# A change to a kernel

A Trainium2 kernel in raw Bass. Each change is traced through the code before it is run; then its result is given, and at the end why.

## The inputs

From the reference program:

~~~python
kernel_name = 'mk_adaln_d2_jaxref_r8_30acf8'
~~~

The reference program's inputs, by name, type and shape:

~~~text
L0_attn_x: float32 [4, 512, 256]
L0_attn_Wq: float32 [256, 256]
L0_attn_Wk: float32 [256, 256]
L0_attn_Wv: float32 [256, 256]
L0_attn_Wo: float32 [256, 256]
L0_attn_bo: float32 [256]
L0_ffn_w_gate: float32 [1024, 256]
L0_ffn_w_up: float32 [1024, 256]
L0_ffn_w_down: float32 [256, 1024]
L0_c: float32 [4, 256]
L0_wmod: float32 [256, 1536]
L1_attn_Wq: float32 [1024, 256]
L1_attn_Wkv: float32 [2048, 256]
L1_attn_q_scale: float32 [128]
L1_attn_k_scale: float32 [128]
L1_attn_Wg: float32 [8, 256]
L1_attn_bg: float32 [8]
L1_attn_Wo: float32 [256, 1024]
L1_ffn_router_w: float32 [8, 256]
L1_ffn_gate_up_proj: float32 [8, 256, 1024]
L1_ffn_down_proj: float32 [8, 512, 256]
L1_ffn_shared_gate_w: float32 [256, 512]
L1_ffn_shared_up_w: float32 [256, 512]
L1_ffn_shared_down_w: float32 [512, 256]
L1_c: float32 [4, 256]
L1_wmod: float32 [256, 1536]
~~~

## The kernel

This version passes the check below. Parts that the changes do not touch are left out, as marked.

~~~python
from contextlib import ExitStack
import concourse.bass as bass
from concourse import mybir
ALU = mybir.AluOpType
ACT = mybir.ActivationFunctionType
AX_X = mybir.AxisListType.X
F32 = mybir.dt.float32
BF16 = mybir.dt.bfloat16
I32 = mybir.dt.int32
P = 128
B, S, E = 4, 512, 256
NT = S // P
TILES = B * NT
KE = E // P
H0, D0 = 16, 16
HG = H0 // 2
F0 = 1024
H1, D1 = 8, 128
INNER = H1 * D1
WIN = 64
NEXP, FE = 8, 512
# ... lines 22 to 24 left out
Q_PARTS = [0, 0, 1, 1, 0, 2]
K_PARTS = [0, 1, 0, 1, 2, 0]
BIAS_ROW = 16 * len(Q_PARTS)
MAX_ROW = BIAS_ROW + 3
STACK = MAX_ROW + 3
KM_W = [S - P * kt for kt in range(NT)]
KM_OFF = [0, 512, 1024, 896]
KM = sum(KM_W)
def program(nc, x_d, cT_d, wmod0_d, wmod1_d, wq0_d, wk0_d, wv0_d, wo0_d, bo_d, wgate_d, wup_d, wdown_d,
# ... lines 34 to 37 left out
    with ExitStack() as ctx:
# ... lines 39 to 42 left out
        x_all = sb("x_all", [P, TILES * E])
        xhat = sb("xhat", [P, NT, E])
        hT = sb("hT", [P, KE, S])
        gates_bc = sb("gates_bc", [P, 24, E])
        modT = sb("modT", [P, 2, 12, B])
        ident = sb("ident", [P, P])
        identb = sb("identb", [P, P], BF16)
        maskq = sb("maskq", [P, P], BF16)
        maskk = sb("maskk", [P, P], BF16)
        maskw = sb("maskw", [P, WIN + P], BF16)
        before = sb("before", [P, P], BF16)
# ... lines 54 to 63 left out
        qscale = sb("qscale", [P, 1])
        kscale = sb("kscale", [P, 1])
        scT = sb("scT", [P, 2, KE, B])
        cT = sb("cT", [P, 2, KE, B])
        small = sb("small", [P, 256])
        AR = 30720
        arena = sb("arena", [P, AR])
        def ar(off, n):
            return arena[:, off:off + n]
        o = 0
        qst = ar(o, 4096).bitcast(BF16).rearrange("p (h n) -> p h n", h=H0); o += 4096
        kst = ar(o, 4096).bitcast(BF16).rearrange("p (h n) -> p h n", h=H0); o += 4096
        parts = ar(o, 3072).bitcast(BF16).rearrange("p (i a n) -> p i a n", i=4, a=3); o += 3072
# ... lines 77 to 79 left out
        ctx0 = ar(o, 1024).rearrange("p (t e) -> p t e", t=NT); o += 1024
        ctxT = ar(o, 1024).rearrange("p (c n) -> p c n", c=KE); o += 1024
        oTs = ar(o, 1024).rearrange("p (i n) -> p i n", i=2); o += 1024
        gabo = ar(o, 1024).rearrange("p (b e) -> p b e", b=B); o += 1024
        rowmax = ar(o, 64).rearrange("p (h t) -> p h t", h=H0); o += 64
        rden = ar(o, 32).rearrange("p (i n) -> p i n", i=2); o += 32
        mres = ar(o, 256).rearrange("p (g n) -> p g n", g=2); o += 256
        mparts = ar(o, 384).bitcast(BF16).rearrange("p (g a n) -> p g a n", g=2, a=3); o += 384
        assert o <= AR
# ... lines 89 to 97 stand in the diff
        o = 0
        qT1 = ar(o, 4096).rearrange("p (h n) -> p h n", h=H1); o += 4096
        kT1 = ar(o, 4096).rearrange("p (h n) -> p h n", h=H1); o += 4096
        v1 = ar(o, 4096).rearrange("p (t n) -> p t n", t=NT); o += 4096
        qn = ar(o, 2048).rearrange("p (i n) -> p i n", i=2); o += 2048
        sq = ar(o, 2048).rearrange("p (i n) -> p i n", i=2); o += 2048
# ... lines 104 to 118 left out
        w0 = [wa(512 * i, 512).rearrange("p (c n) -> p c n", c=KE) for i in range(4)]
        wgate = wa(2048, 2048).rearrange("p (c n) -> p c n", c=KE)
        wup = wa(4096, 2048).rearrange("p (c n) -> p c n", c=KE)
        wdown = wa(6144, 2048).rearrange("p (f n) -> p f n", f=8)
# ... lines 123 to 137 left out
        wg1 = sb("wg1", [P, KE, H1])
        negbg = sb("negbg", [P, 1])
        router = sb("router", [P, KE, NEXP])
# ... lines 141 to 160 left out
        ps = ctx.enter_context(nc.psum_tensor("ps", [P, 8, 512], F32))
        ps_flat = ps[:, :, :].rearrange("p b n -> p (b n)")
        def banks(i, n=2):
            return ps_flat[:, 512 * i:512 * (i + n)]
# ... lines 165 to 173 stand in the diff
        b_xT b_h b_g b_u b_sg b_gt b_o b_tmp b_x
        c_xT c_h c_gr c_gx c_gp c_ge c_g1 c_gate c_p c_sq c_ss c_rk0 c_rk c_qn c_qT c_qe c_v c_ve c_s c_mx c_e c_ri c_pn
# ... lines 176 to 179 left out
        identb_d, maskq_d, maskk_d, maskw_d, before_d, kaug_d = (
# ... lines 181 to 183 left out
        x_rows = x_d.rearrange("b (t p) e -> p b t e", p=P)
        out_rows = out_d.rearrange("b (t p) e -> p (b t) e", p=P)
        def chunks(w):
# ... lines 187 to 215 stand in the diff
                    sp.wait_ge(s["a_p3"], 4 * b + i + 1)
# ... lines 217 to 236 stand in the diff
            sp.dma_start(wkv1, chunks(wkv1_d)).then_inc(s["in_w1"], 16)
            sp.dma_start(wo1, chunks(wo1_d)).then_inc(s["in_w1"], 16)
            sp.wait_ge(s["b_x"], 1 + TILES)
            sp.dma_start(shg, chunks(sg_d)).then_inc(s["in_sh"], 16)
            sp.dma_start(shu, chunks(su_d)).then_inc(s["in_sh"], 16)
            sp.dma_start(shd, chunks(sd_d)).then_inc(s["in_sh"], 16)
            for dst, src in ((r_thr, thr_d), (r_iota, iota_d), (r_incl, incl_d), (r_w8, w8_d)):
                sp.dma_start(dst, src).then_inc(s["in_rt"], 16)
# ... lines 245 to 262 left out
        def _(pool):
            gp = nc.gpsimd
            def ln_pool(n):
                pool.wait_ge(s["ln_var"], n + 1)
                gp.tensor_tensor(rstd[:, :], vareps[:, :], minus_half[:, 0:NT], ALU.pow).then_inc(s["ln_rstd"], 1)
            gp.memset(minus_half[:, :], -0.5).then_inc(s["pre_pool"], 1)
            gp.memset(zero_rows, 0.0).then_inc(s["zero_done"], 1)
# ... lines 270 to 304 stand in the diff
            for i in range(2):
                gp.memset(pr1[:, i, :, 0:WIN], 0.0).then_inc(s["preset"], 1)
# ... lines 307 to 338 left out
        def _(act):
            ac = nc.scalar
            def h_out(n_b, xT_sem, h_sem, layer, shift, scale):
                for c in range(KE):
                    act.wait_ge(xT_sem, KE * n_b + c + 1)
                    ac.activation(hT[:, c, :], ps[:, c, :], ACT.Identity,
                                  bias=modT[:, layer, shift + c, bass.ds(n_b, 1)],
                                  scale=modT[:, layer, scale + c, bass.ds(n_b, 1)]).then_inc(h_sem, 1)
            def ffn_act(b, nf, sgbuf, k):
                for f in range(nf):
                    act.wait_ge(s[k + "_g"], nf * b + f + 1)
                    if f >= 2:
                        act.wait_ge(s[k + "_gt"], nf * b + f - 1)
                    ac.activation(sgbuf[:, f % 2, :], ps[:, 2 + 2 * (f % 3), :], ACT.Silu).then_inc(s[k + "_sg"], 1)
# ... lines 353 to 397 stand in the diff
                act.wait_ge(s["c_gr"], b + 1)
                ac.activation(qn[0:H1, 1, 0:S], ps[0:H1, 0, :], ACT.Exp, bias=negbg[0:H1, 0:1], scale=-1.0)\
                    .then_inc(s["c_gx"], 1)
                def qk_out(u):
                    act.wait_ge(s["c_qT"], 2 * NT * b + u + 1)
                    dst, sc = (qT1, qscale) if u % 2 == 0 else (kT1, kscale)
# ... lines 404 to 437 left out
            def d_part(b):
                act.wait_ge(s["d_h"], b + 1)
                ac.copy(h_all[:, bass.ds(b * (NT * E), NT * E)], hs.rearrange("p t e -> p (t e)"))\
                    .then_inc(s["d_hc"], 1)
                for c in range(KE):
                    act.wait_ge(s["d_yT"], KE * b + c + 1)
# ... lines 444 to 450 stand in the diff
                c_in(b + 1)
                d_part(b)
            c_core(B - 1)
            d_part(B - 1)
            def shared_h(b):
                act.wait_ge(s["d_xT"], KE * b + KE)
                ac.copy(hs.rearrange("p t e -> p (t e)"),
                        h_all[:, bass.ds(b * (NT * E), NT * E)]).then_inc(s["d_hs"], 1)
# ... lines 459 to 490 left out
        def _(dve):
            v = nc.vector
            def ln_stats(n, tile0):
                dve.sem_inc(s["x_settled"], 1)
# ... lines 495 to 501 left out
                v.tensor_scalar(lvar[:, :], lsum[:, :, 1], 1.0 / E, EPS, ALU.mult, ALU.add).then_inc(s["ln_mv"], 1)
                v.scalar_tensor_tensor(out=lsq[:, :], in0=ldif[:, :], scalar=0.25, in1=ldif[:, :], op0=ALU.mult,
                                       op1=ALU.mult).then_inc(s["ln_mv"], 1)
                dve.wait_ge(s["ln_mv"], 5 * n + 5)
                v.tensor_tensor(vareps[:, :], lvar[:, :], lsq[:, :], ALU.add).then_inc(s["ln_var"], 1)
            def ln_apply(n, tile0):
                dve.wait_ge(s["ln_rstd"], n + 1)
                for t in range(NT):
# ... lines 510 to 521 stand in the diff
                    v.tensor_tensor(gbuf[:, f, :], sgbuf[:, f % 2, :], ps[:, 3 + 2 * (f % 3), :], ALU.mult)\
                        .then_inc(s[k + "_gt"], 1)
                    if f == nf // 2 - 1 and ln_tile is not None:
# ... lines 525 to 530 stand in the diff
                             s[k + "_tmp"], s[k + "_x"], t % 2, NT * b + t)
            for k in "abcd":
                dve.sem_inc(s[k + "_x"], 1)
            dve.sem_inc(s["d_hc"], 1)
            dve.sem_inc(s["d_lc"], 1)
            dve.wait_ge(s["in_x0"], 16)
# ... lines 537 to 584 stand in the diff
                    .then_inc(s["a_r1"], 1)
            def v_out(b, i):
# ... lines 587 to 609 stand in the diff
                    if more and n == 1:
# ... lines 611 to 616 stand in the diff
                    v.reciprocal(rd, tok[:, :, :, D0]).then_inc(s["a_rc"], 1)
                    dve.wait_ge(s["a_rc"], 4 * b + n + 1)
# ... lines 619 to 646 stand in the diff
            dve.wait_ge(s["b_x"], 1 + NT)
            ffn_dve(B - 1, 8, gT, sgT, "b", G0 + 1, 2 * B, 0)
            dve.wait_ge(s["b_x"], 1 + TILES)
# ... lines 650 to 656 stand in the diff
                dve.wait_ge(s["c_g1"], b + 1)
                v.reciprocal(g1[:, :], small[:, 0:32]).then_inc(s["c_gate"], 1)
                for u in range(2 * NT):
                    dve.wait_ge(s["c_sq"], 2 * NT * b + u + 1)
                    v.reduce_sum(ssq[:, u % 2, :], sq[:, u % 2, :].rearrange("p (h d) -> p h d", h=H1), AX_X)\
# ... lines 662 to 822 left out
        def _(pe):
            mm, tr = nc.tensor.matmul, nc.tensor.transpose
            def xhat_T(b, n, src, xT_sem):
                for c in range(KE):
# ... lines 827 to 833 stand in the diff
                    if f == 2:
                        pe.wait_ge(s[k + "_x"], NT * b + 1)
                    for name, count, at in before:
                        if at == f:
                            pe.wait_ge(s[name], count)
                    for w, off, done in ((gw, 2, "_g"), (uw, 3, "_u")):
                        for c in range(KE):
# ... lines 841 to 847 stand in the diff
                        last = mm(ps[:, 6 + t // 2, (t % 2) * E:(t % 2 + 1) * E], gbuf[:, f, t * P:(t + 1) * P],
# ... lines 849 to 919 stand in the diff
                        pe.wait_ge(s["a_oT"], 4 * b + n)
                    for kt in range(NT):
                        for j in range(4):
                            h = 4 * n + j
                            last = mm(ps[32 * j:32 * j + 32, 6, kt * P:S], vaug[:, kt, h, :],
# ... lines 925 to 927 left out
                def turn(n):
                    pe.wait_ge(s["a_oT"], 4 * b + n + 1)
                    if n >= 1:
                        pe.wait_ge(s["a_ctx"], 4 * b + n)
                    else:
                        pe.wait_ge(s["a_m2"], 2 * b + 2)
                    for t in range(NT):
                        last = tr(ps[:, 7, t * P:(t + 1) * P], oTs[:, n % 2, t * P:(t + 1) * P], ident[:, :])
                    last.then_inc(s["a_oTT"], 1)
                def km_scores(h):
                    if h >= 2:
                        pe.wait_ge(s["a_exp"], H0 * b + h - 1)
                    if h % HG == 0:
                        pe.wait_ge(s[f"a_mrow{h // HG}"], 48 * b + 48)
                    sc = banks(3 * (h % 2), 3)
                    for kt in (0, 1, 3, 2):
                        at = KM_OFF[kt]
                        mm(sc[:, at:at + KM_W[kt]], kst[0:STACK, h, kt * P:(kt + 1) * P], qst[0:STACK, h, kt * P:S],
# ... lines 946 to 965 stand in the diff
                    km_scores(h)
                    if h == HG:
                        turn(0)
# ... lines 969 to 1000 stand in the diff
            pe.wait_ge(s["preset"], 5)
            def heads_of_rows(bank_in, w, buf, bank_out, made, moved, done, n):
                for c in range(KE):
                    last = mm(ps[0:8, bank_in, :], w[:, c, :], hT[:, c, :], start=(c == 0), stop=(c == KE - 1))
                last.then_inc(s[made], 1)
                pe.wait_ge(s[moved], n + 1)
                pe.sem_inc(s["heads_settled"], 1)
# ... lines 1008 to 1233 left out
    cT = np.stack([a["L0_c"].T.reshape(KE, P, B), a["L1_c"].T.reshape(KE, P, B)]).transpose(2, 0, 1, 3)
# ... lines 1235 to 1258 left out
~~~

## The check

Each version is built for the chip and then run in the instruction-level simulator with its race detector on. The run must end, and the outputs must be finite and agree with the reference within bounds. A version can fail by a data race, a semaphore race, a deadlock, NaN or inf, wrong values, a read of memory that it has not written, or a refusal by the build. The simulator fills memory that was never written with NaN and refuses most reads of bytes that still belong to an earlier tile. The race detector takes semaphore waits and drains, with what follows from them, as order. Queue order serves between TensorE's matmuls and transposes, except in the row-tile case below; on another engine it does not order a compute instruction's write after an earlier compute instruction's read, whatever the distance. It also counts as data races, when nothing orders them, two engines on one PSUM bank and 32-partition quadrant, reads included; two matmuls from different row tiles of one tiling mode into one bank and quadrant; and two Pool instructions in which different Q7 cores both read or both write the same 16 partitions, the cores being counted from each operand's start partition. A wait on an engine's compute instruction covers its earlier compute instructions. Most reads of SBUF or PSUM bytes last written under another tensor's name are refused, padding included.

## Change 1, to the kernel above

~~~diff
--- before.py
+++ after.py
@@ -89,9 +89,10 @@
         zero_rows = ar(AR - 256, 256)
         assert o <= AR - 256
         bo_bc = ctxT[:, 0, 0:256]
-        wmod = [ar(0, 3072).rearrange("p (c n) -> p c n", c=KE), ar(3072, 3072).rearrange("p (c n) -> p c n", c=KE)]
-        sc_bc = ar(6144, 2048).rearrange("p (l c b n) -> p l c b n", l=2, c=KE, b=B)
-        guard = [ar(15360 + 2048 * i, 2048).rearrange("p (k e) -> p k e", k=8) for i in range(4)]
+        wmod = [ar(15360 + 3072 * i, 3072).rearrange("p (c n) -> p c n", c=KE) for i in range(2)]
+        sc_bc = ar(21504, 2048).rearrange("p (l c b n) -> p l c b n", l=2, c=KE, b=B)
+        guard = [oTs[:, 0, :], oTs[:, 1, :]], [ctx0[:, 0:2, :].rearrange("p t e -> p (t e)"),
+                                               ctx0[:, 2:4, :].rearrange("p t e -> p (t e)")]
         gT = ar(15360, 4096).rearrange("p (f n) -> p f n", f=8)
         sgT = ar(19456, 1024).rearrange("p (i n) -> p i n", i=2)
         utmp = sb("utmp", [P, 2, E])
@@ -165,9 +166,9 @@
         def mod_cols(kind):
             return kind * E, kind * E + E
         G0, G1, SC1 = 0, 8, 16
-        names = """in_x0 in_x in_c in_mod in_const in_wqkv in_wo0 in_ffn in_kaug in_bo in_w1 in_sh in_exp in_small1
+        names = """in_x0 in_x in_c in_mod0 in_mod1 in_ident in_const in_wqkv in_wo0 in_ffn in_kaug in_bo in_w1 in_sh in_exp in_small1
         in_rt zero_done zfill
-        setup_v x_settled heads_settled silu_c scbc_done modT_ps modT_done modT_plus bc_ps bc_sb guard_v gates_done gabo_done pre_pool preset
+        setup_v x_settled heads_settled silu_c scbc_done modT_ps modT_done bc_ps bc_sb guard_v gabo_done pre_pool preset
         ln_stats ln_mv ln_var ln_rstd xhat_ready
         a_xT a_h a_qk a_p1 a_r1 a_p2 a_p3 a_stack0 a_stack1 a_v a_vc a_s1 a_max a_mT a_m1 a_m2 a_m3 a_m4 a_mrow0
         a_mrow1 a_s2 a_exp a_pv a_oT a_oTT a_rc a_ctx a_cT a_cTe a_o a_tmp a_x a_xb
@@ -187,29 +188,19 @@
             return w.rearrange("(c p) n -> p c n", p=P)
         @block.sync
         def _(sp):
+            sp.dma_start(cT[:, :, :, :], cT_d).then_inc(s["in_c"], 16)
             sp.dma_start(x_all[:, 0:NT * E].rearrange("p (t e) -> p t e", e=E), x_rows[:, 0]).then_inc(s["in_x0"], 16)
-            sp.dma_start(cT[:, :, :, :], cT_d).then_inc(s["in_c"], 16)
-            sp.dma_start(ident[:, :], ident_d).then_inc(s["in_const"], 16)
-            sp.dma_start(wmod[0], chunks(wmod0_d)).then_inc(s["in_mod"], 16)
-            sp.dma_start(wmod[1], chunks(wmod1_d)).then_inc(s["in_mod"], 16)
+            sp.dma_start(ident[:, :], ident_d).then_inc(s["in_ident"], 16)
+            sp.dma_start(wmod[0], chunks(wmod0_d)).then_inc(s["in_mod0"], 16)
+            for i, w in enumerate((wq0_d, wk0_d, wv0_d)):
+                sp.dma_start(w0[i], chunks(w)).then_inc(s["in_wqkv"], 16)
+            sp.dma_start(kst[BIAS_ROW:STACK], kaug_d).then_inc(s["in_kaug"], 16)
             for dst, src in ((identb[:, :], identb_d), (maskq[:, :], maskq_d), (maskk[:, :], maskk_d),
                              (maskw[:, :], maskw_d), (before[:, :], before_d)):
                 sp.dma_start(dst, src).then_inc(s["in_const"], 16)
-            for i, w in enumerate((wq0_d, wk0_d, wv0_d)):
-                sp.dma_start(w0[i], chunks(w)).then_inc(s["in_wqkv"], 16)
+            sp.dma_start(wmod[1], chunks(wmod1_d)).then_inc(s["in_mod1"], 16)
             sp.dma_start(w0[3], chunks(wo0_d)).then_inc(s["in_wo0"], 16)
             sp.dma_start(bo_bc, bo_d).then_inc(s["in_bo"], 16)
-            for b in range(1, B):
-                sp.dma_start(x_all[:, b * NT * E:(b + 1) * NT * E].rearrange("p (t e) -> p t e", e=E),
-                             x_rows[:, b]).then_inc(s["in_x"], 16)
-            sp.wait_ge(s["bc_ps"], 12)
-            sp.dma_start(kst[BIAS_ROW:STACK], kaug_d).then_inc(s["in_kaug"], 16)
-            sp.dma_start(wgate, chunks(wgate_d)).then_inc(s["in_ffn"], 16)
-            sp.dma_start(wup, chunks(wup_d)).then_inc(s["in_ffn"], 16)
-            sp.dma_start(wdown, chunks(wdown_d)).then_inc(s["in_ffn"], 16)
-            for dst, src in ((wg1[:, :, :], chunks(wg1_d)), (negbg[0:H1, :], bg_d), (qscale[:, :], qs_d),
-                             (kscale[:, :], ks_d), (router[:, :, :], chunks(router_d))):
-                sp.dma_start(dst, src).then_inc(s["in_small1"], 16)
             def stack(b):
                 for i in range(4):
                     g, st, pt = i // 2, (qst, kst)[i % 2], (Q_PARTS, K_PARTS)[i % 2]
@@ -217,20 +208,30 @@
                     for r, part in enumerate(pt):
                         sp.dma_start(st[16 * r:16 * r + 16, HG * g:HG * g + HG, :], parts[:, i, part, :])\
                             .then_inc(s[f"a_stack{g}"], 16)
-            def max_rows(b):
-                for g in range(2):
-                    sp.wait_ge(s["a_m4"], 2 * b + g + 1)
-                    for a in range(3):
-                        sp.dma_start(qst[MAX_ROW + a:MAX_ROW + a + 1, HG * g:HG * g + HG, :],
-                                     mparts[0:32, g, a, :]).then_inc(s[f"a_mrow{g}"], 16)
+            def max_rows(b, g):
+                sp.wait_ge(s["a_m4"], 2 * b + g + 1)
+                for a in range(3):
+                    sp.dma_start(qst[MAX_ROW + a:MAX_ROW + a + 1, HG * g:HG * g + HG, :],
+                                 mparts[0:32, g, a, :]).then_inc(s[f"a_mrow{g}"], 16)
             stack(0)
+            for b in range(1, B):
+                sp.dma_start(x_all[:, b * NT * E:(b + 1) * NT * E].rearrange("p (t e) -> p t e", e=E),
+                             x_rows[:, b]).then_inc(s["in_x"], 16)
+            sp.dma_start(wgate, chunks(wgate_d)).then_inc(s["in_ffn"], 16)
+            sp.dma_start(wup, chunks(wup_d)).then_inc(s["in_ffn"], 16)
+            sp.dma_start(wdown, chunks(wdown_d)).then_inc(s["in_ffn"], 16)
+            max_rows(0, 0)
+            for dst, src in ((wg1[:, :, :], chunks(wg1_d)), (negbg[0:H1, :], bg_d), (qscale[:, :], qs_d),
+                             (kscale[:, :], ks_d), (router[:, :, :], chunks(router_d))):
+                sp.dma_start(dst, src).then_inc(s["in_small1"], 16)
             sp.wait_ge(s["zero_done"], 1)
             for j in range(SLOTS):
                 sp.dma_start(rows_d[j * P:(j + 1) * P, :], zero_rows).then_inc(s["zfill"], 16)
             with sp.Fori(0, B - 1) as b:
-                max_rows(b)
+                max_rows(b, 1)
                 stack(b + 1)
-            max_rows(B - 1)
+                max_rows(b + 1, 0)
+            max_rows(B - 1, 1)
             sp.wait_ge(s["a_x"], 1 + TILES)
             sp.wait_ge(s["zfill"], 16 * SLOTS)
             sp.dma_start(wq1, chunks(wq1_d)).then_inc(s["in_w1"], 16)
@@ -270,35 +271,38 @@
             gp.memset(ones_b[:, :], 1.0).then_inc(s["pre_pool"], 1)
             pool.wait_ge(s["pre_pool"], 2)
             ln_pool(0)
-            pool.wait_ge(s["bc_ps"], 12)
             gp.memset(qst[BIAS_ROW:MAX_ROW], 1.0).then_inc(s["preset"], 1)
             pool.wait_ge(s["preset"], 1)
             gp.memset(vaug[:, :, :, D0:32], 0.0).then_inc(s["preset"], 1)
             pool.wait_ge(s["preset"], 2)
             gp.memset(vaug[:, :, :, D0:D0 + 1], 1.0).then_inc(s["preset"], 1)
-            pool.wait_ge(s["gabo_done"], 1)
-            def third_parts(b, ready, ln=None):
-                xb = x_all[:, bass.ds(b * (NT * E), NT * E)].rearrange("p (t e) -> p t e", e=E)
-                pool.wait_ge(s["xhat_ready"], ready)
-                gp.tensor_tensor(xb, xb, gabo[:, bass.ds(b, 1), :].to_broadcast([P, NT, E]), ALU.add)\
-                    .then_inc(s["a_xb"], 1)
+            def third_parts(b, ln=None):
                 for i in range(4):
                     if i == 2 and ln is not None:
                         ln_pool(ln)
                     pool.wait_ge(s["a_p2"], 4 * b + i + 1)
                     gp.tensor_tensor(parts[:, i, 2, :], resid[:, i, :], parts[:, i, 1, :], ALU.subtract)\
                         .then_inc(s["a_p3"], 1)
-            def third_max_parts(b):
-                for g in range(2):
-                    pool.wait_ge(s["a_m3"], 2 * b + g + 1)
-                    gp.tensor_tensor(mparts[0:32, g, 2, :], mres[0:32, g, :], mparts[0:32, g, 1, :], ALU.subtract)\
-                        .then_inc(s["a_m4"], 1)
-            third_parts(0, NT)
+            def residual_bias(b, ready):
+                xb = x_all[:, bass.ds(b * (NT * E), NT * E)].rearrange("p (t e) -> p t e", e=E)
+                pool.wait_ge(s["xhat_ready"], ready)
+                gp.tensor_tensor(xb, xb, gabo[:, bass.ds(b, 1), :].to_broadcast([P, NT, E]), ALU.add)\
+                    .then_inc(s["a_xb"], 1)
+            def third_max_part(b, g):
+                pool.wait_ge(s["a_m3"], 2 * b + g + 1)
+                gp.tensor_tensor(mparts[0:32, g, 2, :], mres[0:32, g, :], mparts[0:32, g, 1, :], ALU.subtract)\
+                    .then_inc(s["a_m4"], 1)
+            third_parts(0)
+            third_max_part(0, 0)
+            pool.wait_ge(s["gabo_done"], 1)
+            residual_bias(0, NT)
             with pool.Fori(0, B - 1) as b:
-                third_max_parts(b)
+                third_max_part(b, 1)
                 ln_pool(2 * b + 1)
-                third_parts(b + 1, NT * (2 * b + 2), 2 * b + 2)
-            third_max_parts(B - 1)
+                third_parts(b + 1, 2 * b + 2)
+                residual_bias(b + 1, NT * (2 * b + 2))
+                third_max_part(b + 1, 0)
+            third_max_part(B - 1, 1)
             ln_pool(2 * B - 1)
             ln_pool(2 * B)
             pool.wait_ge(s["b_x"], 1 + TILES)
@@ -353,45 +357,56 @@
             act.wait_ge(s["in_c"], 16)
             ac.activation(scT[:, :, :, :].rearrange("p l c b -> p (l c b)"),
                           cT[:, :, :, :].rearrange("p l c b -> p (l c b)"), ACT.Silu).then_inc(s["silu_c"], 1)
-            act.wait_ge(s["modT_plus"], 1)
-            def a_in(b):
-                h_out(b, s["a_xT"], s["a_h"], 0, 0, 2)
-                def second_part(i):
+            act.wait_ge(s["modT_done"], 4)
+            def qk_part(b, i, a):
+                if a == 0:
+                    act.wait_ge(s["a_qk"], 4 * b + i + 1)
+                    ac.copy(parts[:, i, 0, :], ps[:, 2 + i, :]).then_inc(s["a_p1"], 1)
+                else:
                     act.wait_ge(s["a_r1"], 4 * b + i + 1)
                     ac.copy(parts[:, i, 1, :], resid[:, i, :]).then_inc(s["a_p2"], 1)
-                for i in range(4):
-                    act.wait_ge(s["a_qk"], 4 * b + i + 1)
-                    ac.copy(parts[:, i, 0, :], ps[:, 2 + i, :]).then_inc(s["a_p1"], 1)
-                    if i >= 1:
-                        second_part(i - 1)
-                second_part(3)
-            def a_core(b):
-                def max_parts(g):
-                    act.wait_ge(s["a_mT"], 2 * b + g + 1)
-                    ac.copy(mparts[0:32, g, 0, :], ps[0:32, 7, 0:P]).then_inc(s["a_m1"], 1)
-                    act.wait_ge(s["a_m2"], 2 * b + g + 1)
-                    ac.copy(mparts[0:32, g, 1, :], mres[0:32, g, :]).then_inc(s["a_m3"], 1)
-                max_parts(0)
+            def max_parts(b, g):
+                bank = (0, 7)[g]
+                act.wait_ge(s["a_mT"], 2 * b + g + 1)
+                ac.copy(mparts[0:32, g, 0, :], ps[0:32, bank, 0:P]).then_inc(s["a_m1"], 1)
+                act.wait_ge(s["a_m2"], 2 * b + g + 1)
+                ac.copy(mparts[0:32, g, 1, :], mres[0:32, g, :]).then_inc(s["a_m3"], 1)
+            def a_core(b, more):
                 for h in range(H0):
                     if h == HG:
-                        max_parts(1)
+                        max_parts(b, 1)
                     act.wait_ge(s["a_s2"], H0 * b + h + 1)
                     if h >= 8:
                         act.wait_ge(s["a_pv"], 4 * b + (h - 8) // 4 + 1)
                     ac.activation(probs[:, h % 8, :], banks(3 * (h % 2), 3)[:, 0:KM], ACT.Exp,
                                   scale=float(D0) ** -0.5).then_inc(s["a_exp"], 1)
+                if more:
+                    h_out(b + 1, s["a_xT"], s["a_h"], 0, 0, 2)
+                    qk_part(b + 1, 0, 0)
+                    qk_part(b + 1, 0, 1)
+                    qk_part(b + 1, 1, 0)
                 for c in range(KE):
                     act.wait_ge(s["a_cT"], KE * b + c + 1)
                     ac.copy(ctxT[:, c, :], ps[:, c, :]).then_inc(s["a_cTe"], 1)
+                if more:
+                    qk_part(b + 1, 1, 1)
+                    qk_part(b + 1, 2, 0)
+                    qk_part(b + 1, 3, 0)
+                    qk_part(b + 1, 2, 1)
+                    qk_part(b + 1, 3, 1)
             def b_all(b):
                 h_out(b, s["b_xT"], s["b_h"], 0, 6, 8)
                 ffn_act(b, 8, sgT, "b")
-            a_in(0)
+            h_out(0, s["a_xT"], s["a_h"], 0, 0, 2)
+            for i in range(4):
+                qk_part(0, i, 0)
+                qk_part(0, i, 1)
+            max_parts(0, 0)
             with act.Fori(0, B - 1) as b:
-                a_core(b)
-                a_in(b + 1)
+                a_core(b, True)
                 b_all(b)
-            a_core(B - 1)
+                max_parts(b + 1, 0)
+            a_core(B - 1, False)
             b_all(B - 1)
             def c_in(b):
                 h_out(b, s["c_xT"], s["c_h"], 1, 0, 2)
@@ -444,7 +459,8 @@
                     ac.copy(hT[:, c, :], ps[:, c, :]).then_inc(s["d_yh"], 1)
                 act.wait_ge(s["d_lr"], b + 1)
                 ac.copy(lrows, ps[0:NEXP, 2, :]).then_inc(s["d_lx"], 1)
-            act.wait_ge(s["setup_v"], 5)
+            act.wait_ge(s["modT_done"], 6)
+            act.wait_ge(s["setup_v"], 2)
             c_in(0)
             with act.Fori(0, B - 1) as b:
                 c_core(b)
@@ -510,12 +526,13 @@
                     v.tensor_scalar(xhat[:, t, :], x_all[:, bass.ds((tile0 + t) * E, E)], mean[:, t:t + 1],
                                     rstd[:, t:t + 1], ALU.subtract, ALU.mult).then_inc(s["xhat_ready"], 1)
             def x_update(b, tile, src, gate, tmp_sem, x_sem, par, k):
-                v.tensor_tensor(utmp[:, par, :], src, gates_bc[:, bass.ds(gate, 1), :].rearrange("p a e -> p (a e)"),
-                                ALU.mult).then_inc(tmp_sem, 1)
+                v.scalar_tensor_tensor(out=utmp[:, par, :], in0=src, scalar=4.0,
+                                       in1=gates_bc[:, bass.ds(gate, 1), :].rearrange("p a e -> p (a e)"),
+                                       op0=ALU.mult, op1=ALU.mult).then_inc(tmp_sem, 1)
                 dve.wait_ge(tmp_sem, k + 1)
                 xt = x_all[:, bass.ds(tile * E, E)]
                 v.tensor_tensor(xt, xt, utmp[:, par, :], ALU.add).then_inc(x_sem, 1)
-            def ffn_dve(b, nf, gbuf, sgbuf, k, gate0, n_ln=None, ln_tile=None):
+            def ffn_dve(b, nf, gbuf, sgbuf, k, gate0, n_ln=None, ln_tile=None, between=None, after_up=None):
                 for f in range(nf):
                     dve.wait_ge(s[k + "_sg"], nf * b + f + 1)
                     dve.wait_ge(s[k + "_u"], nf * b + f + 1)
@@ -525,6 +542,10 @@
                         ln_stats(n_ln, ln_tile)
                     if f == nf // 2 and ln_tile is not None:
                         ln_apply(n_ln, ln_tile)
+                    if between is not None:
+                        between(f)
+                if after_up is not None:
+                    after_up()
                 for t in range(NT):
                     dve.wait_ge(s[k + "_o"], 2 * b + t // 2 + 1)
                     x_update(b, NT * b + t, ps[:, 6 + t // 2, (t % 2) * E:(t % 2 + 1) * E], gate0 + 2 * b,
@@ -537,48 +558,32 @@
             ln_stats(0, 0)
             ln_apply(0, 0)
             dve.wait_ge(s["silu_c"], 1)
+            mod = ps[:, 7, 0:96].rearrange("p (l j b) -> p l j b", l=2, j=12)
+            def mod_out(layer, j):
+                v.tensor_copy(modT[:, layer, j:j + 2, :], mod[:, layer, j:j + 2, :]).then_inc(s["modT_done"], 1)
+                v.tensor_scalar(modT[:, layer, j + 2:j + 4, :], mod[:, layer, j + 2:j + 4, :], 1.0, None, ALU.add)\
+                    .then_inc(s["modT_done"], 1)
+            dve.wait_ge(s["modT_ps"], 1)
+            mod_out(0, 0)
+            mod_out(0, 6)
             v.tensor_copy(sc_bc.rearrange("p l c b n -> p (l c b) n"),
                           scT[:, :, :, :].rearrange("p l c b -> p (l c b)").unsqueeze(2).to_broadcast([P, 16, P]))\
                 .then_inc(s["scbc_done"], 1)
-            dve.wait_ge(s["modT_ps"], 1)
-            v.tensor_copy(modT[:, :, :, :].rearrange("p l j b -> p (l j b)"), ps[:, 0, 0:96]).then_inc(s["modT_done"], 1)
-            dve.wait_ge(s["modT_done"], 1)
-            v.tensor_scalar(small[:, 0:64].rearrange("p (l j b) -> p l j b", l=2, j=8)[:, :, 0:8, :],
-                            modT[:, :, 2:10, :], 1.0, None, ALU.add).then_inc(s["setup_v"], 1)
-            dve.wait_ge(s["setup_v"], 1)
-            plus = small[:, 0:64].rearrange("p (l j b) -> p l j b", l=2, j=8)
-            v.tensor_copy(modT[:, :, 2:4, :], plus[:, :, 0:2, :]).then_inc(s["setup_v"], 1)
-            v.tensor_copy(modT[:, :, 8:10, :], plus[:, :, 6:8, :]).then_inc(s["setup_v"], 1)
-            dve.wait_ge(s["setup_v"], 3)
-            v.sem_inc(s["modT_plus"], 1)
-            for u in range(12):
-                dve.wait_ge(s["bc_ps"], u + 1)
-                row = 2 * u
-                v.tensor_copy(gates_bc[:, row:row + 2, :].rearrange("p k e -> p (k e)"), ps[:, 1 + u % 7, :])\
+            def gate_rows(u):
+                half_sign, size = guard[u % 2]
+                g = ps[:, 2 + u % 2, :]
+                v.tensor_scalar(half_sign, g, 0.0, 0.5, ALU.is_ge, ALU.subtract).then_inc(s["guard_v"], 1)
+                dve.wait_ge(s["guard_v"], 2 * u + 1)
+                v.tensor_tensor(size, g, half_sign, ALU.mult).then_inc(s["guard_v"], 1)
+                dve.wait_ge(s["guard_v"], 2 * u + 2)
+                v.scalar_tensor_tensor(out=gates_bc[:, 2 * u:2 * u + 2, :].rearrange("p k e -> p (k e)"), in0=size,
+                                       scalar=0.125, in1=half_sign, op0=ALU.max, op1=ALU.mult)\
                     .then_inc(s["bc_sb"], 1)
-            dve.wait_ge(s["bc_sb"], 12)
-            for half in range(2):
-                g = gates_bc[:, 8 * half:8 * half + 8, :]
-                k = 5 * half
-                v.tensor_scalar(guard[0], g, 0.0, None, ALU.is_ge).then_inc(s["guard_v"], 1)
-                v.tensor_scalar(guard[1], g, 0.0, None, ALU.is_lt).then_inc(s["guard_v"], 1)
-                dve.wait_ge(s["guard_v"], k + 2)
-                v.scalar_tensor_tensor(out=guard[2], in0=g, scalar=0.25, in1=guard[0], op0=ALU.max, op1=ALU.mult)\
-                    .then_inc(s["guard_v"], 1)
-                v.scalar_tensor_tensor(out=guard[3], in0=g, scalar=-0.25, in1=guard[1], op0=ALU.min, op1=ALU.mult)\
-                    .then_inc(s["guard_v"], 1)
-                dve.wait_ge(s["guard_v"], k + 4)
-                v.tensor_tensor(g, guard[2], guard[3], ALU.add).then_inc(s["guard_v"], 1)
-            v.tensor_scalar(gates_bc[:, SC1 + 1:SC1 + 8:2, :], gates_bc[:, SC1 + 1:SC1 + 8:2, :], 1.0, None, ALU.add)\
-                .then_inc(s["gates_done"], 1)
-            dve.wait_ge(s["guard_v"], 10)
-            dve.wait_ge(s["gates_done"], 1)
-            dve.wait_ge(s["in_bo"], 16)
-            v.tensor_tensor(gabo, gates_bc[:, 0:8:2, :], bo_bc.unsqueeze(1).to_broadcast([P, B, E]), ALU.mult)\
-                .then_inc(s["gabo_done"], 1)
-            dve.wait_ge(s["gabo_done"], 1)
-            dve.wait_ge(s["preset"], 3)
-            dve.wait_ge(s["in_x"], 16 * (B - 1))
+            def shift_rows(u):
+                g = ps[:, 2 + u % 2, :]
+                v.tensor_copy(gates_bc[:, 2 * u, :], g[:, 0:E])
+                v.tensor_scalar(gates_bc[:, 2 * u + 1, :], g[:, E:2 * E], 1.0, None, ALU.add)\
+                    .then_inc(s["bc_sb"], 1)
             def resid_of(b, i):
                 dve.wait_ge(s["a_p1"], 4 * b + i + 1)
                 v.tensor_tensor(resid[:, i, :], ps[:, 2 + i, :], parts[:, i, 0, :], ALU.subtract)\
@@ -587,23 +592,19 @@
                 dve.wait_ge(s["a_v"], 2 * b + i + 1)
                 v.tensor_copy(vaug[:, 2 * i:2 * i + 2, :, 0:D0],
                               ps[:, 6 + i, :].rearrange("p (t h d) -> p t h d", t=2, h=H0)).then_inc(s["a_vc"], 1)
+            def head_maxima(b, g, bank, u0, u1):
+                for u in range(u0, u1):
+                    h, qt = HG * g + u // 4, u % 4
+                    dve.wait_ge(s["a_s1"], 64 * b + 32 * g + u + 1)
+                    v.reduce_max(rowmax[:, h:h + 1, qt], ps[:, bank + u % 2, 0:(qt + 1) * P], AX_X)\
+                        .then_inc(s["a_max"], 1)
+            def max_resid(b, g):
+                dve.wait_ge(s["a_m1"], 2 * b + g + 1)
+                v.tensor_tensor(mres[0:32, g, :], ps[0:32, (0, 7)[g], 0:P], mparts[0:32, g, 0, :], ALU.subtract)\
+                    .then_inc(s["a_m2"], 1)
             def a_core(b, more):
-                for u in range(16):
-                    h, qt = 2 * (u // 4), u % 4
-                    dve.wait_ge(s["a_s1"], 48 * b + u + 1)
-                    v.reduce_max(rowmax[:, h:h + 2, qt], ps[:, 2 * (u % 2):2 * (u % 2) + 2, 0:(qt + 1) * P], AX_X)\
-                        .then_inc(s["a_max"], 1)
-                dve.wait_ge(s["a_m1"], 2 * b + 1)
-                v.tensor_tensor(mres[0:32, 0, :], ps[0:32, 7, 0:P], mparts[0:32, 0, 0, :], ALU.subtract)\
-                    .then_inc(s["a_m2"], 1)
-                for u in range(32):
-                    h, qt = HG + u // 4, u % 4
-                    dve.wait_ge(s["a_s1"], 48 * b + 16 + u + 1)
-                    v.reduce_max(rowmax[:, h:h + 1, qt], ps[:, 6 + u % 2, 0:(qt + 1) * P], AX_X)\
-                        .then_inc(s["a_max"], 1)
-                dve.wait_ge(s["a_m1"], 2 * b + 2)
-                v.tensor_tensor(mres[0:32, 1, :], ps[0:32, 7, 0:P], mparts[0:32, 1, 0, :], ALU.subtract)\
-                    .then_inc(s["a_m2"], 1)
+                head_maxima(b, 1, 6, 0, 32)
+                max_resid(b, 1)
                 if more:
                     ln_stats(2 * b + 1, (b + 1) * NT)
                 for n in range(4):
@@ -611,6 +612,8 @@
                         ln_apply(2 * b + 1, (b + 1) * NT)
                     dve.wait_ge(s["a_pv"], 4 * b + n + 1)
                     v.tensor_copy(oTs[:, n % 2, :], ps[:, 6, :]).then_inc(s["a_oT"], 1)
+                    if more and n == 3:
+                        resid_of(b + 1, 0)
                     dve.wait_ge(s["a_oTT"], 4 * b + n + 1)
                     tok = ps[:, 7, :].rearrange("p (t j c) -> p t j c", t=NT, j=4)
                     rd = rden[:, n % 2, :].rearrange("p (t j) -> p t j", t=NT)
@@ -619,28 +622,49 @@
                     v.tensor_tensor(ctx0[:, :, 4 * n * D0:4 * (n + 1) * D0].rearrange("p t (j d) -> p t j d", j=4),
                                     tok[:, :, :, 0:D0], rd.unsqueeze(3).to_broadcast([P, NT, 4, D0]), ALU.mult)\
                         .then_inc(s["a_ctx"], 1)
+                if more:
+                    resid_of(b + 1, 1)
                 dve.wait_ge(s["a_xb"], b + 1)
                 for t in range(NT):
                     dve.wait_ge(s["a_o"], 2 * b + t // 2 + 1)
-                    x_update(b, NT * b + t, ps[:, 6 + t // 2, (t % 2) * E:(t % 2 + 1) * E], G0 + 2 * b,
+                    x_update(b, NT * b + t, ps[:, t // 2, (t % 2) * E:(t % 2 + 1) * E], G0 + 2 * b,
                              s["a_tmp"], s["a_x"], t % 2, NT * b + t)
                 dve.wait_ge(s["a_x"], 1 + NT * b + NT)
             for i in range(4):
                 resid_of(0, i)
             for i in range(2):
                 v_out(0, i)
+            dve.wait_ge(s["in_bo"], 16)
+            for u in range(12):
+                dve.wait_ge(s["bc_ps"], u + 1)
+                if u < 8:
+                    gate_rows(u)
+                else:
+                    shift_rows(u)
+                if u == 3:
+                    dve.wait_ge(s["bc_sb"], 4)
+                    v.scalar_tensor_tensor(out=gabo, in0=gates_bc[:, 0:8:2, :], scalar=4.0,
+                                           in1=bo_bc.unsqueeze(1).to_broadcast([P, B, E]), op0=ALU.mult,
+                                           op1=ALU.mult).then_inc(s["gabo_done"], 1)
+                    dve.wait_ge(s["modT_ps"], 2)
+                    mod_out(1, 0)
+                if u >= 4:
+                    head_maxima(0, 0, 0, 4 * (u - 4), 4 * (u - 3))
+            max_resid(0, 0)
+            dve.wait_ge(s["gabo_done"], 1)
+            dve.wait_ge(s["bc_sb"], 12)
+            dve.wait_ge(s["in_x"], 16 * (B - 1))
             with dve.Fori(0, B - 1) as b:
                 a_core(b, True)
                 ln_stats(2 * b + 2, b * NT)
-                resid_of(b + 1, 0)
-                resid_of(b + 1, 1)
+                resid_of(b + 1, 2)
+                resid_of(b + 1, 3)
                 dve.wait_ge(s["a_xT"], KE * (b + 1) + KE)
                 ln_apply(2 * b + 2, b * NT)
-                resid_of(b + 1, 2)
-                resid_of(b + 1, 3)
                 v_out(b + 1, 0)
                 v_out(b + 1, 1)
-                ffn_dve(b, 8, gT, sgT, "b", G0 + 1)
+                ffn_dve(b, 8, gT, sgT, "b", G0 + 1, between=lambda f: head_maxima(b + 1, 0, 0, 4 * f, 4 * f + 4),
+                        after_up=lambda: max_resid(b + 1, 0))
             a_core(B - 1, False)
             ln_stats(2 * B - 1, (B - 1) * NT)
             ln_apply(2 * B - 1, (B - 1) * NT)
@@ -650,7 +674,7 @@
             dve.wait_ge(s["in_small1"], 16 * 5)
             v.tensor_scalar(qscale[:, :], qscale[:, :], 8.0, None, ALU.mult).then_inc(s["setup_v"], 1)
             v.tensor_scalar(negbg[0:H1, :], negbg[0:H1, :], -1.0, None, ALU.mult).then_inc(s["setup_v"], 1)
-            dve.wait_ge(s["setup_v"], 5)
+            dve.wait_ge(s["setup_v"], 2)
             def c_in(b):
                 dve.wait_ge(s["c_gp"], b + 1)
                 v.tensor_scalar(small[:, 0:32], ps[:, 1, 0:32], 1.0, None, ALU.add).then_inc(s["c_g1"], 1)
@@ -827,7 +851,7 @@
                     for t in range(NT):
                         last = tr(ps[:, c, t * P:(t + 1) * P], src[:, t, c * P:(c + 1) * P], ident[:, :])
                     last.then_inc(xT_sem, 1)
-            def ffn_up(b, nf, gw, uw, k, before=()):
+            def ffn_up(b, nf, gw, uw, k, before=(), between=None):
                 for f in range(nf):
                     if f >= 3:
                         pe.wait_ge(s[k + "_gt"], nf * b + f - 2)
@@ -841,7 +865,9 @@
                             last = mm(ps[:, off + 2 * (f % 3), :], w[:, c, f * P:(f + 1) * P], hT[:, c, :],
                                       start=(c == 0), stop=(c == KE - 1))
                         last.then_inc(s[k + done], 1)
-            def ffn_down(b, nf, dw, gbuf, k):
+                    if between is not None:
+                        between(f)
+            def ffn_down(b, nf, dw, gbuf, k, after_first=None):
                 pe.wait_ge(s[k + "_gt"], nf * b + nf)
                 for t in range(NT):
                     for f in range(nf):
@@ -849,71 +875,55 @@
                                   dw[:, f, :], start=(f == 0), stop=(f == nf - 1))
                     if t % 2 == 1:
                         last.then_inc(s[k + "_o"], 1)
-            pe.wait_ge(s["in_mod"], 32)
-            pe.wait_ge(s["silu_c"], 1)
-            for layer in range(2):
-                for j in range(12):
+                    if t == 0 and after_first is not None:
+                        after_first()
+            def mod_columns(layer, chunks_of_mod):
+                for j in chunks_of_mod:
                     for c in range(KE):
                         at = (layer * 12 + j) * B
-                        last = mm(ps[:, 0, at:at + B], wmod[layer][:, c, j * P:(j + 1) * P], scT[:, layer, c, :],
+                        last = mm(ps[:, 7, at:at + B], wmod[layer][:, c, j * P:(j + 1) * P], scT[:, layer, c, :],
                                   start=(c == 0), stop=(c == KE - 1))
-            last.then_inc(s["modT_ps"], 1)
-            pe.wait_ge(s["scbc_done"], 1)
-            jobs = [(0, b, (2, 5)) for b in range(B)] + [(1, b, (2, 5)) for b in range(B)]
-            jobs += [(1, b, (3, 4)) for b in range(B)]
-            for u, (layer, b, kinds) in enumerate(jobs):
-                if u >= 7:
-                    pe.wait_ge(s["bc_sb"], u - 6)
+                last.then_inc(s["modT_ps"], 1)
+            mod_jobs = [(0, b, (2, 5)) for b in range(B)] + [(1, b, (2, 5)) for b in range(B)]
+            mod_jobs += [(1, b, (3, 4)) for b in range(B)]
+            def mod_rows(u):
+                layer, b, kinds = mod_jobs[u]
+                if u >= 2:
+                    pe.wait_ge(s["bc_sb"], u - 1)
                 for i, kind in enumerate(kinds):
                     lo, hi = mod_cols(kind)
                     for c in range(KE):
-                        last = mm(ps[:, 1 + u % 7, i * E:(i + 1) * E], sc_bc[:, layer, c, b, :],
+                        last = mm(ps[:, 2 + u % 2, i * E:(i + 1) * E], sc_bc[:, layer, c, b, :],
                                   wmod[layer][:, c, lo:hi], start=(c == 0), stop=(c == KE - 1))
                 last.then_inc(s["bc_ps"], 1)
-            pe.wait_ge(s["modT_done"], 1)
-            pe.wait_ge(s["bc_sb"], 12)
-            pe.wait_ge(s["in_const"], 16 * 6)
-            pe.wait_ge(s["in_wqkv"], 48)
-            pe.wait_ge(s["in_wo0"], 16)
-            pe.wait_ge(s["in_kaug"], 16)
-            pe.wait_ge(s["preset"], 3)
-            pe.wait_ge(s["pre_pool"], 2)
-            def a_in(b, ready):
-                pe.wait_ge(s["xhat_ready"], ready)
-                xhat_T(b, b, xhat, s["a_xT"])
-                pe.wait_ge(s["a_h"], KE * b + KE)
-                for i in range(4):
-                    for c in range(KE):
-                        last = mm(ps[:, 2 + i, :], w0[i % 2][:, c, (i // 2) * P:(i // 2 + 1) * P], hT[:, c, :],
-                                  start=(c == 0), stop=(c == KE - 1))
-                    last.then_inc(s["a_qk"], 1)
-                pe.wait_ge(s["a_x"], NT * b + 1)
+            def project_qk(b, i):
+                for c in range(KE):
+                    last = mm(ps[:, 2 + i, :], w0[i % 2][:, c, (i // 2) * P:(i // 2 + 1) * P], hT[:, c, :],
+                              start=(c == 0), stop=(c == KE - 1))
+                last.then_inc(s["a_qk"], 1)
+            def project_v(b):
                 for t in range(NT):
                     for c in range(KE):
                         last = mm(ps[:, 6 + t // 2, (t % 2) * E:(t % 2 + 1) * E], hT[:, c, t * P:(t + 1) * P],
                                   w0[2][:, c, :], start=(c == 0), stop=(c == KE - 1))
                     if t % 2 == 1:
                         last.then_inc(s["a_v"], 1)
-            def a_core(b):
-                def qm_scores(bank, h, qt):
-                    mm(ps[:, bank, 0:(qt + 1) * P], qst[0:MAX_ROW, h, qt * P:(qt + 1) * P],
+            def max_units(b, g, bank, u0, u1):
+                for u in range(u0, u1):
+                    h, qt = HG * g + u // 4, u % 4
+                    if u == 0:
+                        pe.wait_ge(s[f"a_stack{g}"], (16 * 12) * b + 16 * 12)
+                    if u >= 2:
+                        pe.wait_ge(s["a_max"], 64 * b + 32 * g + u - 1)
+                    mm(ps[:, bank + u % 2, 0:(qt + 1) * P], qst[0:MAX_ROW, h, qt * P:(qt + 1) * P],
                        kst[0:MAX_ROW, h, 0:(qt + 1) * P], start=True, stop=False)
-                    return mm(ps[:, bank, qt * P:(qt + 1) * P], identb[:, :], maskq[:, :], start=False, stop=True)
-                def turn_max(g):
-                    tr(ps[0:32, 7, 0:P], rowmax[:, HG * g:HG * g + HG, :].rearrange("p h t -> p (h t)"), ident[:, :])\
-                        .then_inc(s["a_mT"], 1)
-                pe.wait_ge(s["a_stack0"], (16 * 12) * b + 16 * 12)
-                pe.wait_ge(s["a_r1"], 4 * b + 4)
-                pe.wait_ge(s["b_x"], NT * b + 1)
-                for u in range(16):
-                    if u >= 2:
-                        pe.wait_ge(s["a_max"], 48 * b + u - 1)
-                    qm_scores(2 * (u % 2), 2 * (u // 4), u % 4)
-                    qm_scores(2 * (u % 2) + 1, 2 * (u // 4) + 1, u % 4).then_inc(s["a_s1"], 1)
-                pe.wait_ge(s["a_max"], 48 * b + 16)
-                pe.wait_ge(s["a_vc"], 2 * b + 2)
-                turn_max(0)
-                pe.wait_ge(s["a_stack1"], (16 * 12) * b + 16 * 12)
+                    mm(ps[:, bank + u % 2, qt * P:(qt + 1) * P], identb[:, :], maskq[:, :], start=False, stop=True)\
+                        .then_inc(s["a_s1"], 1)
+            def turn_max(b, g):
+                pe.wait_ge(s["a_max"], 64 * b + 32 * g + 32)
+                tr(ps[0:32, (0, 7)[g], 0:P], rowmax[:, HG * g:HG * g + HG, :].rearrange("p h t -> p (h t)"),
+                   ident[:, :]).then_inc(s["a_mT"], 1)
+            def a_core(b, more):
                 def pv(n):
                     pe.wait_ge(s["a_exp"], H0 * b + 4 * n + 4)
                     if n >= 1:
@@ -946,20 +956,14 @@
                            start=True, stop=False)
                         last = mm(sc[:, at:at + P], identb[:, :], maskk[:, :], start=False, stop=True)
                     last.then_inc(s["a_s2"], 1)
-                def max_units(h):
-                    for u in range(4 * h, 4 * h + 4):
-                        if u >= 2:
-                            pe.wait_ge(s["a_max"], 48 * b + 16 + u - 1)
-                        elif u == 1:
-                            pe.wait_ge(s["a_m2"], 2 * b + 1)
-                        qm_scores(6 + u % 2, HG + u // 4, u % 4).then_inc(s["a_s1"], 1)
-                max_units(0)
+                pe.wait_ge(s["a_vc"], 2 * b + 2)
+                pe.wait_ge(s["b_x"], NT * b + 1)
+                max_units(b, 1, 6, 0, 4)
                 for h in range(HG):
                     km_scores(h)
                     if h < HG - 1:
-                        max_units(h + 1)
-                pe.wait_ge(s["a_max"], 48 * b + 48)
-                turn_max(1)
+                        max_units(b, 1, 6, 4 * h + 4, 4 * h + 8)
+                turn_max(b, 1)
                 pv(0)
                 pv(1)
                 for h in range(HG, H0):
@@ -969,32 +973,76 @@
                         turn(1)
                     if h == HG + 5:
                         pv(2)
+                turn(2)
                 pv(3)
-                turn(2)
+                if more:
+                    pe.wait_ge(s["xhat_ready"], NT * (2 * b + 2))
+                    xhat_T(b + 1, 0, xhat, s["a_xT"])
+                    pe.wait_ge(s["a_h"], KE * (b + 1) + KE)
+                    project_qk(b + 1, 0)
                 turn(3)
+                if more:
+                    project_qk(b + 1, 1)
                 pe.wait_ge(s["a_ctx"], 4 * b + 4)
                 xhat_T(b, 0, ctx0, s["a_cT"])
                 pe.wait_ge(s["a_cTe"], KE * b + KE)
                 for t in range(NT):
                     for c in range(KE):
-                        last = mm(ps[:, 6 + t // 2, (t % 2) * E:(t % 2 + 1) * E], ctxT[:, c, t * P:(t + 1) * P],
+                        last = mm(ps[:, t // 2, (t % 2) * E:(t % 2 + 1) * E], ctxT[:, c, t * P:(t + 1) * P],
                                   w0[3][:, c, :], start=(c == 0), stop=(c == KE - 1))
                     if t % 2 == 1:
                         last.then_inc(s["a_o"], 1)
-            def b_all(b, ready, before):
-                pe.wait_ge(s["xhat_ready"], ready)
+                if more:
+                    project_qk(b + 1, 2)
+                    project_qk(b + 1, 3)
+                    project_v(b + 1)
+            def b_all(b, more):
+                pe.wait_ge(s["xhat_ready"], NT * (2 * b + 3) if more else NT * 2 * B)
                 xhat_T(b, B + b, xhat, s["b_xT"])
                 pe.wait_ge(s["b_h"], KE * b + KE)
-                ffn_up(b, 8, wgate, wup, "b", before)
-                ffn_down(b, 8, wdown, gT, "b")
-            a_in(0, NT)
+                if more:
+                    ffn_up(b, 8, wgate, wup, "b", [("a_r1", 4 * b + 8, 0), ("a_vc", 2 * b + 4, 2)],
+                           lambda f: max_units(b + 1, 0, 0, 4 * f, 4 * f + 4))
+                    ffn_down(b, 8, wdown, gT, "b", lambda: turn_max(b + 1, 0))
+                else:
+                    ffn_up(b, 8, wgate, wup, "b")
+                    ffn_down(b, 8, wdown, gT, "b")
+            pe.wait_ge(s["in_mod0"], 16)
+            pe.wait_ge(s["silu_c"], 1)
+            mod_columns(0, (0, 1, 2, 3, 6, 7, 8, 9))
+            pe.wait_ge(s["in_ident"], 16)
+            pe.wait_ge(s["xhat_ready"], NT)
+            xhat_T(0, 0, xhat, s["a_xT"])
+            pe.wait_ge(s["in_wqkv"], 48)
+            pe.wait_ge(s["a_h"], KE)
+            for i in range(4):
+                project_qk(0, i)
+            project_v(0)
+            pe.wait_ge(s["scbc_done"], 1)
+            pe.wait_ge(s["a_r1"], 2)
+            for u in range(12):
+                if u == 4:
+                    pe.wait_ge(s["in_mod1"], 16)
+                    pe.wait_ge(s["a_vc"], 2)
+                    mod_columns(1, range(4))
+                    pe.wait_ge(s["in_const"], 16 * 5)
+                    pe.wait_ge(s["in_kaug"], 16)
+                    pe.wait_ge(s["preset"], 3)
+                mod_rows(u)
+                if u >= 4:
+                    max_units(0, 0, 0, 4 * (u - 4), 4 * (u - 3))
+            turn_max(0, 0)
+            pe.wait_ge(s["bc_sb"], 12)
+            pe.wait_ge(s["a_r1"], 4)
+            pe.wait_ge(s["modT_done"], 6)
+            pe.wait_ge(s["in_wo0"], 16)
             pe.wait_ge(s["in_ffn"], 48)
+            pe.wait_ge(s["pre_pool"], 2)
             with pe.Fori(0, B - 1) as b:
-                a_core(b)
-                a_in(b + 1, NT * (2 * b + 2))
-                b_all(b, NT * (2 * b + 3), [("a_r1", 4 * b + 8, 0), ("a_vc", 2 * b + 4, 2)])
-            a_core(B - 1)
-            b_all(B - 1, NT * 2 * B, [("a_x", 1 + TILES, 2)])
+                a_core(b, True)
+                b_all(b, True)
+            a_core(B - 1, False)
+            b_all(B - 1, False)
             pe.wait_ge(s["in_w1"], 48)
             pe.wait_ge(s["in_small1"], 16 * 5)
             pe.wait_ge(s["b_x"], 1 + TILES)
~~~

### Trace

1. Hunks in order.
- `wmod` moves to arena words 15360..21504, `sc_bc` to 21504..23552; `guard` aliases `oTs` and `ctx0`.
- Semaphores: `in_mod0`, `in_mod1`, `in_ident` added; `in_mod`, `modT_plus`, `gates_done` removed.
- SP: loads reordered; the `bc_ps` wait before `kaug_d` removed; `max_rows` split per group.
- Pool: waits on `bc_ps` 12 removed; `residual_bias` and `third_max_part` split out.
- ACT: waits on `modT_done` 4 and 6; `qk_part`; `max_parts` reads bank 0 or 7.
- DVE: `mod_out` from bank 7; `gate_rows`/`shift_rows` from banks 2, 3; `head_maxima`; `x_update` times 4, attention source banks 0, 1.
- PE: `mod_columns` into bank 7; `max_units`; projections of batch b+1 moved into `a_core`.

2. Counts. `in_const` carries five DMAs, wait 80. `modT_done`: 4 after layer 0, 6 after `mod_out(1, 0)`. `setup_v` now has two increments, wait 2. `a_s1` and `a_max` give 64 per batch: group 0 is 64b+1..32, group 1 is 64b+33..64, issued in that order. All agree.

3. Gate value. `half_sign` = ±0.5, `size` = |g|/2, max(|g|/2, 0.125)·(±0.5) = sign·max(|g|, 0.25)/4. Both `x_update` and `gabo` multiply by 4.0, so the old clamp is recovered. `shift_rows` u = 8..11 writes rows 16..23 with +1 on odd rows, as before. Readers of rows 16..23 in the later phases are left out.

4. Layer 1 columns. Only `modT[:, 1, 0:4]` is written; the printed reader `h_out(..., 1, 0, 2)` uses j = 0..3. Any further readers would be in lines left out. `mod_out(0, 6)` reads j = 6..9, written by `mod_columns(0, ...)`.

5. Bank 7 in the prologue. Does `project_v(0)` overwrite bank 7 under `mod_out`? It follows `a_h` 2, which ACT raises after `modT_done` 4. `mod_columns(1, ...)` follows `a_vc` 2. `max_units(0, 1, 6, ...)` follows `modT_done` 6. Closed.

6. Pool presets. `qst` and `kst` no longer overlap `wmod`, and `vaug` does not either, provided `vaug` lies below 15360 (lines 77 to 79 are left out). The DVE wait on `preset` 3 is gone, while `v_out(0, i)` writes `vaug[..., 0:D0]` and Pool writes columns 16..31: disjoint bytes. Also `v_out(0)` follows `a_v`; PE reads of `vaug` follow `preset` 3. `ln_pool(0)` precedes the memsets unchanged.

7. Arena overlap. `gT` and `sgT` (15360..20480) cover `wmod`; their first writes follow `b_g`/`b_u`, which PE raises after all `mod_rows`. The buffers of lines 77 to 79 may overlap `wmod` or `sc_bc`; `probs` is first written after `a_s2`, hence after PE's last `wmod` read. `resid` is written earlier, at `resid_of(0, 0)`; its offset is left out.

8. Banks 2, 3 in the prologue. `mod_rows(0)` and `(1)` follow `a_r1` 2, which follows `a_p1` 2, so ACT and DVE have left both banks. `mod_rows(u)` waits `bc_sb` u−1; `bc_sb` rides on the last DVE instruction of job u−2 and covers the earlier PSUM reads, including the increment-less copy in `shift_rows`.

9. `guard` reuse on DVE. Job u writes `half_sign` of `guard[u % 2]`, last read by job u−2's `scalar_tensor_tensor`. DVE queue order does not serve here. DVE waits `bc_ps` u+1, which PE raises after `bc_sb` u−1, the increment of that reader. Ordered through PE. Later writes of `oTs`/`ctx0` follow `bc_sb` 12 on DVE.

10. Prologue liveness. DVE u = 3 waits `modT_ps` 2, for which PE at u = 4 needs only `a_vc` 2 and DMAs. `max_units` u = 0 needs `a_stack0` 192, from `a_p3` 2, from ACT parts already issued. PE unit u needs `a_max` u−1; at job 5, units 4, 5 need `a_max` 3, 4 from DVE job 4. No cycle. Banks 0, 1 were last read by `h_out`, covered by `a_h` 2.

11. `a_core` start. `km_scores(0)` writes banks 0..2 after `a_mrow0`, which follows `a_m4`, `a_m3`, `a_m2`, so the reads of bank 0 by `max_parts(b, 0)` and `max_resid` are done; bank 1 is covered by `a_max` in `turn_max`. Banks 6, 7 follow `a_vc` and `b_x` NT·b+1 (all updates of batch b−1, offset 1). `pv(0)` follows `a_max` 64b+64.

12. End of `a_core`, more. `pv(3)` waits `a_exp` 16b+16, so banks 0..5 are free for `xhat_T(b + 1)` and `project_qk`. `hT` is rewritten by ACT after `a_xT`, following earlier PE reads. `xhat_T(ctx0)` into banks 0, 1 follows `a_h`. The output projection into banks 0, 1 follows `a_cTe`. `project_v(b + 1)` writes banks 6, 7 and `v_out` writes `vaug` after `a_ctx` 4b+4, which covers the `oTs` copy and the bank 7 reads. `parts` of b+1 overwrites data whose stack DMAs PE waited for; the reads of `resid` are covered by `a_p3`, which SP waited for before those DMAs. `stack(b + 1)` waits `a_p3`, after PE's `km_scores` of b; rows 0..95 only.

13. Liveness there. DVE n = 3: `resid_of(b + 1, 0)` needs `a_p1`, from `project_qk(b + 1, 0)`, which needs `xhat_ready` from n = 1 and `turn(2)` earlier. ACT `qk_part(b + 1, 1, 0)` needs `turn(3)` passed, needing `a_ctx` 4b+3, done at n = 2. `qk_part(b + 1, 1, 1)` follows `resid_of(b + 1, 1)`. Pool `ln_pool(2b + 2)` at i = 2 needs `ln_stats`, needing `a_xb` b+1, issued in the earlier trip. No cycle.

14. `b_all`: do the `b_xT` transposes into banks 0, 1 race `x_update`? They wait `xhat_ready` NT·(2b+3), raised by `ln_apply(2b + 2)`, later on DVE; that wait covers earlier DVE instructions. For the last batch NT·8 = 32 is LN 7, also after the updates. `h_out` for b overwrites `hT` after `b_xT`, behind `project_v(b + 1)` on PE.

15. `max_units(b + 1, 0, 0, ...)` inside `ffn_up`. Banks 0, 1 follow `b_h`. Liveness: PE unit 4f+2 needs `a_max` from DVE's `between(f)`, after `gt(f)`, which needs `b_u` f, issued before. `a_stack0` for b+1 needs `a_p3` 4b+6, earlier. `turn_max(b + 1, 0)` follows `a_max`; DVE `max_resid` waits `a_m1`; ACT reaches it after the silus; `turn_max` comes after t = 0 of `ffn_down`, needing only `b_gt`. `rowmax` group 0 rewrite follows `a_s1`, later on PE than the old transpose. `mparts` group 0 rewrite follows `a_mrow0` through PE; `mres` follows `a_m4` likewise. `max_rows(b + 1, 0)` writes row `MAX_ROW`.. while group units read `0:MAX_ROW`: disjoint partitions.

16. Shared DMA semaphores. `a_stack0` for b+1 is issued only after PE passed the wait for b. `in_x` 48 is waited by DVE before `ln_stats(1)`; Pool's `residual_bias(b + 1)` follows through `xhat_ready`. `residual_bias(0)` follows `xhat_ready` 4 and `gabo_done`. `bo_bc` in `ctxT` is read before `a_cTe` writes: `gabo` precedes `a_max` 32 on DVE, which PE waits for.

17. Forecast. No printed access is left unordered, no count disagrees and no cycle appears. The riskiest new access is the reuse of `guard[u % 2]` on DVE, closed by `pe.wait_ge(s["bc_sb"], u - 1)` with `dve.wait_ge(s["bc_ps"], u + 1)`. The version is expected to pass; the remaining risk lies in the arena offsets left out.

Verdict before the run: it passes the check (chance of passing: 72 in 100).

### Result

The version failed with a data race.

~~~text
RaceCondition: Serialization hazard (Pool instruction with Q7 core 6 writing SBUF partitions 96-111 then Pool instruction with Q7 core 0 writing SBUF partitions 96-111): the earlier instruction is Pool instruction #9 and engine Pool is only synchronized with Pool instructions through #7 when the current instruction issues; two Q7 cores both reading, or both writing, the same 16 SBUF partitions at the same time can corrupt data and hang the Pool engine (seen on trn2 hardware). Make the Pool engine wait for the earlier instruction's completion before it issues the current one.
Earlier instruction:
I-310 :  PL TensorTensor wait:S[s_ln_var]>=1 out=[dt.float32@rstd_set:[[4, 128], [1, 4]]] in=[dt.float32@vareps_set:[[4, 128], [1, 4]], dt.float32@minus_half_set:[[8, 128], [1, 4]]] op=AluOpType.pow  update:S[s_ln_rstd]++1
Current instruction:
I-311 :  PL Memset out=[dt.bfloat16@arena_set+5898240:[[61440, 3], [1, 8192]]] mode=Const constant=16256  update:S[s_preset]++1
~~~

## Trying a fix

The earlier instruction, #9, is the `pow` of `ln_pool(0)`: `rstd` covers 128 partitions, so core 6 writes 96-111. The current one is the memset of `qst[BIAS_ROW:MAX_ROW]`: `BIAS_ROW` is 16 * 6 = 96, so core 0 writes there, on three partitions. Pool is known complete only through #7. The removed `pool.wait_ge(s["bc_ps"], 12)` supplied the missing order: DVE passed `ln_rstd` 1 in `ln_apply(0, 0)` before raising `scbc_done`, which PE awaited before `bc_ps`. A repair can make Pool wait for the `pow` itself. `ln_rstd` 1 does so without bringing back the wait for the gate rows. The following `vaug` memsets already wait for `preset` 1 and 2, and the other printed Pool operands start at partition 0, so no second place needs mending.

~~~diff
--- before.py
+++ after.py
@@ -272,4 +272,5 @@
             pool.wait_ge(s["pre_pool"], 2)
             ln_pool(0)
+            pool.wait_ge(s["ln_rstd"], 1)
             gp.memset(qst[BIAS_ROW:MAX_ROW], 1.0).then_inc(s["preset"], 1)
             pool.wait_ge(s["preset"], 1)
~~~

The wait counts the completion of the `pow`, so all its cores are done before core 0 touches 96-111. No deadlock follows: the `pow` needs only `ln_var` 1, already awaited, and later `ln_rstd` increments come after this wait in Pool. No count or buffer changes. The remaining risk is a second fault in the reordered prologue or batch overlap, which the early stop may have hidden; the printed orderings there appear closed. Chance of passing: 83 in 100.

The patched version passed the check.

The run confirms that waiting for `ln_rstd` 1 closes the reported pair and that no further fault stops the check; the patched version was not run on a chip. The patch cures the fault, since the wait is on the earlier write's own increment. It gives up only the overlap of that write with the first preset. The Pool work left out was not read for the try, but passed the check.

## Why change 1 failed

The deciding rule, from the check's text, counts the cores from each operand's start partition, so disjoint bytes do not help. Before the change, `pool.wait_ge(s["bc_ps"], 12)` stood between the two writes and implied the first one's completion through DVE and PE. The message reports corruption and hangs seen on trn2. The Trainium skill, "GPSIMD Engine Reference", agrees that consecutive Pool instructions are no barrier between cores.

The trace in hindsight. Step 6 went wrong: "`ln_pool(0)` precedes the memsets unchanged." This is false. The diff removes a wait from exactly that place, and step 1 had listed the removal (one such wait on Pool, not several).

The step assumed that the wait only kept the presets off `wmod`, so it compared byte ranges and never asked what else the wait ordered. The printed code gave the start partition of `qst[BIAS_ROW:MAX_ROW]`, directly after a write to `rstd[:, :]`, and the check's text names that pairing as a race. The `pool.wait_ge(s["preset"], 1)` after this memset, likely there for the same reason, was a further hint.

Step 17's "No printed access is left unordered" is therefore false too, and its riskiest access was the wrong one. The trace named no fault at all. One smaller statement in it is loose, without bearing on the result. In step 7, `gT` and `sgT` (15360..20480) cover only part of `wmod`, which runs to 21504. The semaphore values in steps 2, 10 and 16 agree with the code, and the patched version passed with them unchanged.

To carry over. When a wait on the Pool queue is removed, list the Pool instructions that it separated and compare their operands' start partitions, even where the bytes are disjoint. A write that starts at partition 96 next to a 128-partition write needs a wait on the earlier instruction's increment, or on something that follows from it as `bc_ps` 12 did, or an explicit drain, to pass the check.
